# A change to a kernel

A Trainium2 kernel in raw Bass. Each change is traced through the code before it is run; then its result is given, and at the end why.

## The inputs

From the reference program:

~~~python
kernel_name = 'mk_decoder_postln_d2_seqx_r8_72f971'
~~~

The reference program's inputs, by name, type and shape:

~~~text
x: float32 [8, 256, 128]
ctx_1024: float32 [8, 256, 128]
L0_attn_wq: float32 [128, 128]
L0_attn_wk: float32 [128, 128]
L0_attn_wv: float32 [128, 128]
L0_attn_wo: float32 [128, 128]
L0_attn_Aq: float32 [128, 8]
L0_attn_Bq: float32 [8, 128]
L0_attn_Av: float32 [128, 8]
L0_attn_Bv: float32 [8, 128]
L0_xattn_W_Q: float32 [128, 128]
L0_xattn_b_Q: float32 [128]
L0_xattn_W_K: float32 [128, 128]
L0_xattn_b_K: float32 [128]
L0_xattn_W_V: float32 [128, 128]
L0_xattn_b_V: float32 [128]
L0_xattn_W_O: float32 [128, 128]
L0_xattn_b_O: float32 [128]
L0_ffn_weight_q: int8 [128, 128]
L0_ffn_weight_scale: float32 [128]
L0_ffn_bias: float32 [128]
L1_attn_Wq: float32 [128, 128]
L1_attn_Wk: float32 [128, 128]
L1_attn_Wv: float32 [128, 128]
L1_attn_Wb: float32 [128, 4]
L1_attn_conv_q_w: float32 [128, 4]
L1_attn_conv_k_w: float32 [128, 4]
L1_attn_conv_v_w: float32 [128, 4]
L1_attn_fir_short_w: float32 [4, 32, 5]
L1_attn_fir_long_w: float32 [4, 32, 64]
L1_attn_mlp_w1: float32 [144, 128]
L1_attn_mlp_b1: float32 [128]
L1_attn_mlp_w2: float32 [128, 4]
L1_attn_mlp_b2: float32 [4]
L1_attn_log_temp: float32 [4, 1]
L1_attn_o_norm_w: float32 [32]
L1_attn_Wo: float32 [128, 128]
L1_xattn_Wq: float32 [128, 128]
L1_xattn_bq: float32 [128]
L1_xattn_Wk: float32 [128, 128]
L1_xattn_bk: float32 [128]
L1_xattn_Wv: float32 [128, 128]
L1_xattn_bv: float32 [128]
L1_xattn_Wo: float32 [128, 128]
L1_xattn_bo: float32 [128]
L1_ffn_Wg: float32 [128, 16]
L1_ffn_bg: float32 [16]
L1_ffn_bias: float32 [16]
L1_ffn_W1: float32 [16, 128, 256]
L1_ffn_b1: float32 [16, 256]
L1_ffn_W2: float32 [16, 256, 128]
L1_ffn_b2: float32 [16, 128]
~~~

## The kernel

This version passes the check below. Parts that the changes do not touch are left out, as marked.

~~~python
from contextlib import ExitStack
import concourse.bass as bass
import numpy as np
from concourse import mybir
F32 = mybir.dt.float32
BF16 = mybir.dt.bfloat16
I32 = mybir.dt.int32
ACT = mybir.ActivationFunctionType
ALU = mybir.AluOpType
AX = mybir.AxisListType
P = 128
B, S = 8, 256
GB = 2
G = B // GB
T = GB * S
NT = T // P
H, DH = 16, 8
HP, HG = 2, 8
# ... lines 19 to 65 left out
class Turn:
    def __init__(self, eng, loop, start=0):
        self.eng, self.start, self.done = eng, start, {}
        self.tmp = [eng.alloc_register(f"wait_{loop}_{k}") for k in range(4)]
        self.n = 0
        for per in sorted(set(PER.values())):
            self.done[per] = eng.alloc_register(f"done_{loop}_{per}")
            eng.reg_mov(self.done[per], start * per)
    def value(self, per, n):
        self.n += 1
        r = self.tmp[self.n % len(self.tmp)]
        self.eng.reg_add(r, self.done[per], n)
        return r
    def next(self):
        for per, r in self.done.items():
            self.eng.reg_add(r, r, per)
def decoder(nc, A, out):
    ctx = ExitStack()
    with ctx:
# ... lines 85 to 87 left out
        def sem(name):
            name = STEPS[name][0] if name in STEPS else name
            if name not in sems:
                sems[name] = ctx.enter_context(nc.semaphore("s_" + name.replace(".", "_")))
            return sems[name]
        def at(name, i, n, later=0):
            if name not in STEPS:
                return sem(name), i.value(PER[name], n + later * PER[name])
            kind, earlier = STEPS[name]
            return sem(name), i.value(PER[kind], n + earlier + later * PER[kind] + BEFORE.get(kind, 0))
        def stage(kind, prefix, counts):
            for signal, n in counts.items():
                shared = f"{kind}.{signal}"
                STEPS[f"{prefix}.{signal}"] = (shared, PER.get(shared, 0))
                STAGE[f"{prefix}.{signal}"] = n
                PER[shared] = PER.get(shared, 0) + n
        bkA = ctx.enter_context(nc.psum_tensor("bkA", [P, 2, 512], F32))
        bkB = ctx.enter_context(nc.psum_tensor("bkB", [P, 2, 2, 512], F32))
        bkC = ctx.enter_context(nc.psum_tensor("bkC", [P, 512], F32))
# ... lines 107 to 112 stand in the diff
        lora = sb("lora", [8, NLORA])
        ident16 = sb("ident16", [P, P], BF16)
        mask16 = sb("mask16", [P, 2, 2, P], BF16)
# ... lines 116 to 129 left out
        qf = sb("qf", [P, 2, T])
        rt = sb("rt", [P, 2, T])
        part = sb("part", [P, 2, 3, T], BF16)
        resid = sb("resid", [P, 2, T])
        stk = sb("stk", [P, 2, HG, T], BF16)
        vaug = sb("vaug", [P, NT, H, 32])
        oe = sb("oe", [P, 2, 512])
        mx = sb("mx", [P, GB, 2, HP, HG])
# ... lines 138 to 159 left out
        scratch = nc.dram_tensor("stack_scratch", [2, 3 * P, T], BF16, kind="Internal").ap()
        x3_d, v_d, dl_d, sh_d = (nc.dram_tensor(n, [B * S, P], F32, kind="Internal").ap().rearrange("(n p) c -> p n c", p=P)
                                 for n in ("x3_scratch", "v_scratch", "delta_scratch", "short_scratch"))
# ... lines 163 to 169 stand in the diff
                "nmT": 2, "s2": H, "exp": H, "pv": H,
                "ov": UNITS, "ot": UNITS, "rec": UNITS, "o": UNITS, "oT_ps": 1, "oT": 1, "oproj": 1, "y": 1})
        def norm_counts(p, transposed):
            stage("N", p, {"bst": NT, "mv": 6, "root": 1, "r0": 1, "newton": 4, "x": NT})
            if transposed:
                stage("N", p, {"xT_ps": 1, "xT": 1})
        def attention_pe(pe, p, i, q_ready, kvT, rope, causal, bias, keys_of=None):
            if rope:
                pe.wait_ge(*at("P.xT", i, 1))
            else:
                pe.wait_ge(*q_ready)
                nc.tensor.matmul(bkA[:, 0, :], w(f"{p}_q"), xT[:, :], start=True, stop=True).then_inc(sem(f"{p}.proj"), 1)
            for t in range(NT):
                o = bkB[:, 1, 0, t * P:(t + 1) * P]
# ... lines 184 to 187 left out
            if rope:
                pe.wait_ge(*at("P.stk", i, PER["P.stk"]))
            else:
                pe.wait_ge(*at(f"{p}.stk", i, STAGE[f"{p}.stk"]))
                pe.wait_ge(*at(f"{p}.rot", i, 2))
            if keys_of:
                keys_pe(pe, keys_of, i)
            def score_rows(b, j, n):
# ... lines 196 to 205 stand in the diff
                        mm = nc.tensor.matmul(o[:, hh, :], stk[r, 0, g + hh, c0:c0 + P],
                                              stk[r, 1, g + hh, b * S:b * S + kw],
                                              start=hh == 0, stop=not causal and hh == 1, skip_group_check=True)
                    if causal:
                        mm = nc.tensor.matmul(o[:, :, kw - P:kw], ident16[:, :], mask16[:, 0, :, :],
                                              start=False, stop=True, skip_group_check=True)
                    mm.then_inc(sem(f"{p}.s1"), 1)
            def max_rows(b):
                pe.wait_ge(*at(f"{p}.mparts", i, 5 * (b + 1)))
                for qt in range(2):
                    mm = nc.tensor.transpose(bkA16[:, qt * P:(qt + 1) * P],
                                             mx16[:, qt, :, :].rearrange("q a c -> q (a c)"), ident16[:, :])
                mm.then_inc(sem(f"{p}.nmT_ps"), 1)
            def score_cols(b, j, n):
# ... lines 220 to 222 left out
                for kt in range(2):
                    q0 = P if causal and kt else 0
                    for hh in range(2):
                        o = bkB[:, n % 2, kt, hh * (S - q0):(hh + 1) * (S - q0)]
# ... lines 227 to 231 left out
                        mm = nc.tensor.matmul(o, stk[r, 1, g + hh, b * S + kt * P:b * S + (kt + 1) * P],
                                              stk[r, 0, g + hh, b * S + q0:(b + 1) * S],
                                              start=False, stop=not causal and hh == 1, skip_group_check=True)
                    if causal:
                        o = bkB[:, n % 2, kt, 0:2 * (S - q0)].rearrange("k (h q) -> k h q", h=2)[:, :, 0:P]
                        mm = nc.tensor.matmul(o, ident16[:, :], mask16[:, 1, :, :], start=False, stop=True, skip_group_check=True)
                mm.then_inc(sem(f"{p}.s2"), 1)
            def weigh_values(b, j, n):
                hp, g, m = j % 2, j // 2 * 2, n // 4
                pe.wait_ge(*at(f"{p}.exp", i, n + 1))
                if n == 0:
                    pe.wait_ge(*at(f"{p}.v", i, 1))
                if n % 4 == 0 and m >= 2:
                    pe.wait_ge(*at(f"{p}.o", i, m - 1))
                for hh in range(2):
                    c = g % 4 + hh
                    for kt in range(2):
                        q0 = P if causal and kt else 0
                        at0 = kt * 512 + hh * (S - q0)
                        mm = nc.tensor.matmul(unit_bank(m)[32 * c:32 * c + 32, hp * S + q0:(hp + 1) * S],
                                              vaug[:, 2 * b + kt, hp * HG + g + hh, :], pT[:, n % 2, at0:at0 + S - q0],
                                              start=kt == 0, stop=kt == 1, skip_group_check=True)
                mm.then_inc(sem(f"{p}.pv"), 1)
# ... lines 255 to 259 left out
            pairs = H // 2
            for j in range(pairs):
                score_rows(0, j, j)
            if keys_of:
                pe.wait_ge(*at(f"{keys_of}.rot", i, 1))
            for b in range(GB):
# ... lines 266 to 268 left out
                    pe.wait_ge(*at(f"{p}.v", i, 1))
                for j in range(pairs):
                    n = b * pairs + j
# ... lines 272 to 282 stand in the diff
                mm = nc.tensor.transpose(bkD[:, t * P:(t + 1) * P], o_tm[:, t, :, :].rearrange("q h d -> q (h d)"), ident)
            mm.then_inc(sem(f"{p}.oT_ps"), 1)
            pe.wait_ge(*at(f"{p}.oT", i, 1))
            for t in range(NT):
                o = bkA[:, 0, t * P:(t + 1) * P]
# ... lines 288 to 290 left out
            mm.then_inc(sem(f"{p}.oproj"), 1)
        def attention_dve(dve, p, i, rope, causal, bias, keys_of=None):
# ... lines 293 to 298 stand in the diff
                hp, g = j % 2, j // 2 * 2
                for qt in range(2):
                    u = 2 * n + qt
# ... lines 302 to 308 stand in the diff
                dve.wait_ge(*at(f"{p}.max", i, 16 * (b + 1)))
                if b:
# ... lines 311 to 313 left out
                nc.vector.tensor_tensor(mr[:, 0], m, mx16[:, :, :, 0:8], ALU.subtract).then_inc(s, 1)
# ... lines 315 to 317 left out
                nc.vector.tensor_tensor(mr[:, 1], mr[:, 0], mx16[:, :, :, 8:16], ALU.subtract).then_inc(s, 1)
# ... lines 319 to 337 left out
            pairs = H // 2
            for j in range(pairs):
                maxima(0, j, j)
            max_parts(0)
            for j in range(pairs):
                maxima(1, j, j + pairs)
# ... lines 344 to 352 left out
            nc.vector.tensor_tensor(y[:, :, :], bkA[:, 0, :].rearrange("q (t c) -> q t c", t=NT),
                                    (xn if rope else xg)[:, :, :], ALU.add).then_inc(sem(f"{p}.y"), 1)
        def attention_act(act, p, i, rope, causal, keys_of=None):
# ... lines 356 to 362 stand in the diff
                           bkB[:, 1, 0, :].rearrange("k (t h d) -> k t h d", t=NT, h=H)).then_inc(sem(f"{p}.v"), 1)
            if keys_of:
                keys_act(act, keys_of, i, 0)
                keys_act(act, keys_of, i, 1)
            pairs = H // 2
            for b in range(GB):
                act.wait_ge(*at(f"{p}.nmT_ps", i, b + 1))
                if b:
                    act.wait_ge(*at(f"{p}.s2", i, b * pairs))
                nc.scalar.mul(nmT[:, :, :].rearrange("c t q -> c (t q)"), bkA16[:, 0:S], -1.0).then_inc(sem(f"{p}.nmT"), 1)
                for j in range(pairs):
                    n = b * pairs + j
# ... lines 375 to 378 left out
                    nc.scalar.activation(pT[:, n % 2, 0:wd], bkB[:, n % 2, :, :].rearrange("k t c -> k (t c)")[:, 0:wd],
# ... lines 380 to 382 left out
        def keys_pe(pe, p, i):
            nc.tensor.matmul(bkD[:, :], w(f"{p}_k"), cT[:, :], start=True, stop=True).then_inc(sem(f"{p}.proj"), 1)
        def keys_dve(dve, p, i, later=0):
            dve.wait_ge(*at(f"{p}.proj", i, 1, later))
            nc.vector.tensor_scalar(qf[:, 1, :], bkD[:, :], w(f"{p}_bk"), None, ALU.add).then_inc(sem(f"{p}.rot"), 1)
# ... lines 388 to 399 stand in the diff
                nc.gpsimd.tensor_tensor(resid[:, n, :], qf[:, n, :], part[:, n, 0, :], ALU.subtract).then_inc(sem(f"{p}.rest"), 1)
            for n in range(2):
# ... lines 402 to 409 stand in the diff
        def stack_sp(sp, p, i, n, later=0, unused=None):
            waits = [at(f"{p}.scr{n}", i, 16, later)] + ([at(unused, i, H)] if unused else [])
# ... lines 412 to 415 left out
            for a in range(HP):
                for s0, k, j in runs:
                    d0 = 64 * a + DH * s0
# ... lines 419 to 425 stand in the diff
                    "P.scr0": 16, "P.scr1": 16, "P.stk": 18 * 16})
        def start_in_pe(pe, i, later):
            pe.wait_ge(*at("P.in", i, 32, later))
            for t in range(NT):
                nc.tensor.transpose(bkC[:, t * P:(t + 1) * P], xn[:, t, :], ident)
# ... lines 431 to 433 left out
        def start_qk_pe(pe, i, later):
            pe.wait_ge(*at("P.xT", i, 2, later))
            for n, (name, bank) in enumerate((("L0_q", bkA[:, 0, :]), ("L0_qs", bkA[:, 1, :]), ("L0_k", bkC[:, :]), ("L0_ks", bkD[:, :]))):
                nc.tensor.matmul(bank, w(name), xT[:, :], start=True, stop=True).then_inc(sem("P.proj"), 1)
        def start_dve(dve, i, later):
            v3 = lambda a: a.rearrange("p (b s) -> p b s", b=GB)
            for n, banks in enumerate(((bkA[:, 0, :], bkA[:, 1, :]), (bkC[:, :], bkD[:, :]))):
                for x in range(2):
                    dve.wait_ge(*at("P.proj", i, 2 * n + x + 1, later))
                    nc.vector.tensor_tensor(v3(rt[:, x, :]), v3(banks[x]),
                                            w(("rope_c", "rope_s")[x]).rearrange("p (o s) -> p o s", o=1).to_broadcast([P, GB, S]),
                                            ALU.mult).then_inc(sem("P.rot"), 1)
                dve.wait_ge(*at("P.rot", i, 3 * n + 2, later))
                nc.vector.tensor_tensor(qf[:, n, :], rt[:, 0, :], rt[:, 1, :], ALU.add).then_inc(sem("P.rot"), 1)
                if n == 0:
                    dve.wait_ge(*at("P.rot", i, 3, later))
        def start_act(act, i, later):
            act.wait_ge(*at("P.T_ps", i, 1, later))
            nc.scalar.copy(xT[:, :], bkC[:, :]).then_inc(sem("P.xT"), 1)
            nc.scalar.copy(cT[:, :], bkD[:, :]).then_inc(sem("P.xT"), 1)
            for n in range(2):
                act.wait_ge(*at("P.rot", i, 3 * (n + 1), later))
                nc.scalar.copy(part[:, n, 0, :], qf[:, n, :]).then_inc(sem("P.parts"), 1)
            for n in range(2):
                act.wait_ge(*at("P.rest", i, n + 1, later))
                nc.scalar.copy(part[:, n, 1, :], resid[:, n, :]).then_inc(sem("P.parts"), 1)
        def norm_dve(dve, p, i, y_ready):
# ... lines 461 to 466 left out
            nc.vector.tensor_tensor(bdif[:, :], bst[:, :, 1], bst[:, :, 4], ALU.subtract).then_inc(s, 1)
# ... lines 468 to 485 left out
            for t in range(NT):
                nc.vector.tensor_scalar(xg[:, t, :], y[:, t, :], mean[:, t:t + 1], rstd[:, t:t + 1], ALU.subtract, ALU.mult).then_inc(sem(f"{p}.x"), 1)
        def norm_act(act, p, i, dst):
            act.wait_ge(*at(f"{p}.mv", i, 6))
            nc.scalar.activation(root[:, :], var[:, :], ACT.Sqrt, bias=eps_ln[:, :]).then_inc(sem(f"{p}.root"), 1)
            if dst is not None:
                act.wait_ge(*at(f"{p}.xT_ps", i, 1))
                nc.scalar.copy(dst, bkA[:, 1, :].rearrange("c (b s) -> c b s", b=GB)).then_inc(sem(f"{p}.xT"), 1)
# ... lines 494 to 501 left out
        def ffn_dve(dve, i):
# ... lines 503 to 514 left out
            nc.vector.tensor_scalar(xq16[:, :, :], xq[:, :, :], MAGIC, None, ALU.subtract).then_inc(sem("F.xq"), 1)
# ... lines 516 to 541 left out
        NH, DV, BLK = 4, 32, 32
# ... lines 543 to 556 left out
        kT = sb("kT", [P, NT, 2 * P], life=first)
        kz = sb("kz", [P, 2, NH, P], life=first)
        MT = sb("MT", [P, NT, NH, 2 * P], life=first)
# ... lines 560 to 565 left out
        u1 = sb("u1", [P, GB, NH, DV], life=first)
        wT = sb("wT", [P, GB, P], life=first)
        Sbd = sb("Sbd", [P, GB, P], life=first)
        vTp = sb("vTp", [P, GB, SHORT - 1 + S], life=first)
        d_tm = sb("d_tm", [P, GB, 2, P], life=first)
# ... lines 571 to 585 left out
        def delta_pe(pe, i):
# ... lines 587 to 596 left out
            pe.wait_ge(*at("P.rot", i, 6, 1))
# ... lines 598 to 617 left out
            for t in range(NT):
                if t >= 2:
                    pe.wait_ge(*at("D.trc", i, t - 1))
                for n, a in enumerate((kb[:, t, :, :], qkn[:, t, 0:NH, :])):
                    mm = nc.tensor.transpose(bkA[:, t % 2, n * P:(n + 1) * P], a.rearrange("q h d -> q (h d)"), ident)
                mm.then_inc(sem("D.tr"), 1)
            for t in range(NT):
# ... lines 625 to 628 left out
                for h in range(NH):
                    mm = nc.tensor.matmul(bkB[:, t % 2, h // 2, h % 2 * 2 * P:(h % 2 + 1) * 2 * P], kz[:, t % 2, h, :], kT[:, t, :],
# ... lines 631 to 652 left out
            for t in range(NT):
                for h in range(NH):
                    mm = nc.tensor.matmul(bkB[:, t // 2, t % 2, h * P:(h + 1) * P], Cm[:, 1, t * NH + h, :], LT[:, t * NH + h, :],
                                          start=True, stop=True)
                mm.then_inc(sem("D.g"), 1)
            for n in range(NU):
                for b in range(GB):
# ... lines 660 to 670 left out
            for b in range(GB):
# ... lines 672 to 674 left out
            for b in range(GB):
                mm = nc.tensor.transpose(bkC[:, b * P:(b + 1) * P], uz[:, 2 * b + 1, 1, :, :].rearrange("q h d -> q (h d)"), ident)
            mm.then_inc(sem("D.state"), 1)
            for b in range(GB):
                for h in range(NH):
                    mm = nc.tensor.matmul(bkB[:, 0, 0, b * P + h * DV:b * P + (h + 1) * DV], MT[:, 2 * b, h, P:2 * P], uz[:, 2 * b, 0, h, :],
                                          start=True, stop=True, skip_group_check=True)
            mm.then_inc(sem("D.o"), 1)
            pe.wait_ge(*at("D.Sbd", i, 1))
            pe.wait_ge(*at("D.uz", i, 3))
            for b in range(GB):
                mm = nc.tensor.matmul(bkD[:, b * P:(b + 1) * P], wT[:, b, :], Sbd[:, b, :], start=True, stop=True)
            mm.then_inc(sem("D.state"), 1)
            pe.wait_ge(*at("D.zz", i, 2 * (NU - 1) + 1))
            for b in range(GB):
                nc.tensor.matmul(bkB[:, 0, 1, b * P:(b + 1) * P], kT[:, 2 * b + 1, P:2 * P], Sbd[:, b, :],
                                 start=True, stop=False, skip_group_check=True)
                for h in range(NH):
                    mm = nc.tensor.matmul(bkB[:, 0, 1, b * P + h * DV:b * P + (h + 1) * DV], MT[:, 2 * b + 1, h, P:2 * P], u1[:, b, h, :],
                                          start=False, stop=True, skip_group_check=True)
            mm.then_inc(sem("D.o"), 1)
        def delta_sp(sp, k, i):
            tiles = bass.ds(k * NT, NT)
            start_sp(sp, i, 1)
            for src, dst, ready in ((qkv[:, :, 2 * P:3 * P], v_d, at("D.silu", i, 1)), (xg[:, :, :], x3_d, at("n2.x", i, NT)),
                                    (sh_tm[:, :, :], sh_d, at("D.shc", i, 1)),
                                    (d_tm[:, :, :, :].rearrange("p b s c -> p (b s) c"), dl_d, at("D.oc", i, 2))):
                sp.wait_ge(*ready)
                sp.dma_start(dst[:, tiles, :], src).then_inc(sem("free"), 16)
        def delta_act(act, i):
# ... lines 705 to 708 left out
            nc.scalar.activation(qkv[:, :, :].rearrange("p (a b) c -> p a b c", a=2), bkB[:, :, :, 0:3 * P], ACT.Silu).then_inc(sem("D.silu"), 1)
            act.wait_ge(*at("D.vT", i, 1))
            nc.scalar.copy(vTp[:, :, SHORT - 1:], bkC[:, :].rearrange("c (b s) -> c b s", b=GB)).then_inc(sem("D.vTc"), 1)
            act.wait_ge(*at("D.ss", i, 1))
            nc.scalar.activation(ssr[:, :], ss[:, :], ACT.Sqrt, bias=eps_l2[:, :]).then_inc(sem("D.root"), 1)
            for t in range(NT):
                act.wait_ge(*at("D.tr", i, t + 2))
                nc.scalar.copy(kT[:, t, :], bkA[:, t % 2, 0:2 * P]).then_inc(sem("D.trc"), 1)
# ... lines 717 to 728 left out
            for t in (2, 3):
                act.wait_ge(*at("D.g", i, t + 1))
                nc.scalar.copy(LT[:, t * NH:(t + 1) * NH, :], bkB[:, t // 2, t % 2, :].rearrange("p (h c) -> p h c", h=NH)).then_inc(sem("D.expA"), 1)
            for b in range(GB):
# ... lines 733 to 735 left out
            nc.scalar.copy(wT[:, :, :], bkC[:, 0:GB * P].rearrange("p (b c) -> p b c", b=GB)).then_inc(sem("D.uz"), 1)
        def delta_pool(pool, k, i):
            split_pool(pool, "P", i, 1)
            pool.wait_ge(*at("D.silu", i, 1))
            qk = qkv[:, :, 0:2 * P].rearrange("p t (h d) -> p t h d", d=DV)
            nc.gpsimd.tensor_tensor(sq[:, :, :, :], qk, qk, ALU.mult).then_inc(sem("D.sq"), 1)
            bb = beta[:, :].rearrange("p (t h o) -> p t h o", h=NH, o=1).to_broadcast([P, NT, NH, DV])
            pool.wait_ge(*at("D.beta", i, 2))
            nc.gpsimd.tensor_tensor(vb, qkv[:, :, 2 * P:3 * P].rearrange("p t (h d) -> p t h d", d=DV), bb, ALU.mult).then_inc(sem("D.vkb"), 1)
            pool.wait_ge(*at("D.qkn", i, 1))
            nc.gpsimd.tensor_tensor(kb, qkn[:, :, NH:2 * NH, :], bb, ALU.mult).then_inc(sem("D.vkb"), 1)
            A = MT[:, :, :, 0:P].rearrange("p t h c -> p (t h) c")
            def masked(out, name, done):
                nc.gpsimd.tensor_tensor(out, A, dw(name).rearrange("p (o c) -> p o c", o=1).to_broadcast([P, NT * NH, P]),
                                        ALU.mult).then_inc(done, 1)
# ... lines 751 to 756 left out
        def delta_dve(dve, k, i):
# ... lines 758 to 776 left out
            nc.vector.tensor_tensor(qkn[:, :, :, :], qkv[:, :, 0:2 * P].rearrange("p t (h d) -> p t h d", d=DV),
                                    rn[:, :].rearrange("p (t h o) -> p t h o", t=NT, o=1).to_broadcast([P, NT, 2 * NH, DV]),
# ... lines 779 to 781 left out
            for t in range(NT + 2):
                if t < NT:
# ... lines 784 to 787 left out
                    for h in range(NH):
                        r = slice(DV * h, DV * (h + 1))
                        nc.vector.tensor_copy(kz[r, t % 2, h, :], bkC[r, t * P:(t + 1) * P]).then_inc(sem("D.kz"), 1)
                if t >= 2:
                    dve.wait_ge(*at("D.gram", i, t - 1))
                    nc.vector.tensor_tensor(MT[:, t - 2, :, :], bkB[:, t % 2, :, :].rearrange("p a (b c) -> p (a b) c", b=2),
# ... lines 794 to 796 left out
            nc.vector.tensor_tensor(Cm[:, 0, :, :], MT[:, :, :, 0:P].rearrange("p t h c -> p (t h) c"),
                                    dw("level0").rearrange("p (o c) -> p o c", o=1).to_broadcast([P, NT * NH, P]),
                                    ALU.mult).then_inc(sem("D.msk"), 1)
            for l in range(LEVELS):
                for a in range(2):
# ... lines 802 to 807 left out
                    nc.vector.tensor_tensor(Tc[:, half(a), :], prev, new, ALU.subtract).then_inc(sem("D.tc"), 1)
# ... lines 809 to 820 left out
            for t in (0, 1):
                dve.wait_ge(*at("D.g", i, t + 1))
                nc.vector.tensor_copy(LT[:, t * NH:(t + 1) * NH, :], bkB[:, t // 2, t % 2, :].rearrange("p (h c) -> p h c", h=NH)).then_inc(sem("D.expD"), 1)
            for n in range(NU - 1):
                for b in range(GB):
                    dve.wait_ge(*at("D.mmZ", i, 2 * n + b + 1))
                    nc.vector.tensor_tensor(qkv[:, 2 * b:2 * b + 2, 0:2 * P],
                                            vkb[:, 2 * b:2 * b + 2, :, :, :].rearrange("p t a h d -> p t (a h d)"),
                                            bkA[:, b, :].rearrange("p (t c) -> p t c", t=2), ALU.subtract).then_inc(sem("D.zz"), 1)
            dve.wait_ge(*at("D.state", i, 1))
            nc.vector.tensor_tensor(Sbd[:, :, :], bkD[:, 0:GB * P].rearrange("p (b c) -> p b c", b=GB),
                                    dw("heads").rearrange("p (o c) -> p o c", o=1).to_broadcast([P, GB, P]),
                                    ALU.mult).then_inc(sem("D.Sbd"), 1)
            dve.wait_ge(*at("D.o", i, 1))
            nc.vector.tensor_copy(d_tm[:, :, 0, :], bkB[:, 0, 0, 0:GB * P].rearrange("p (b c) -> p b c", b=GB)).then_inc(sem("D.oc"), 1)
            dve.wait_ge(*at("D.state", i, 3))
            nc.vector.tensor_tensor(u1[:, :, :, :], uz[:, :, 0, :, :].rearrange("p (b s) h d -> p s b h d", s=2)[:, 1],
                                    bkD[:, 0:GB * P].rearrange("p (b h d) -> p b h d", b=GB, h=NH), ALU.subtract).then_inc(sem("D.zz"), 1)
            dve.wait_ge(*at("D.o", i, 2))
            nc.vector.tensor_copy(d_tm[:, :, 1, :], bkB[:, 0, 1, 0:GB * P].rearrange("p (b c) -> p b c", b=GB)).then_inc(sem("D.oc"), 1)
        attention_counts("L0", True)
        attention_counts("X0", False)
        for n, transposed in (("n0", True), ("n1", False), ("n2", True)):
            norm_counts(n, transposed)
        stage("N", "D", {"root": 1, "r0": 1, "newton": 4})
# ... lines 846 to 848 left out
        x_view = A["x"].rearrange("(n p) c -> p n c", p=P)
        c_view = A["ctx"].rearrange("(n p) c -> p n c", p=P)
        out_view = out.rearrange("(n p) c -> p n c", p=P)
        @block.sync
        def _(sp):
            for n in range(4):
                sp.dma_start(DW[32 * n:32 * n + 32, :], A["DW"][32 * n:32 * n + 32, :]).then_inc(sem("free"), 16)
            sp.dma_start(lora[:, :], A["lora"]).then_inc(s_lora, 16)
            sp.dma_start(rows[:, :], A["rows"]).then_inc(s_rows, 16)
            sp.dma_start(W[:, :], A["W"]).then_inc(s_w, 16)
            sp.dma_start(conv_bc[:, :, :], A["conv"]).then_inc(sem("load_DW"), 16)
            sp.dma_start(Wqkv[:, :], A["Wqkv"]).then_inc(sem("load_DW"), 16)
            sp.dma_start(ffn_wi[:, :], A["ffn_w"]).then_inc(s_wi, 16)
            sp.dma_start(xn[:, :, :], x_view[:, 0:NT, :]).then_inc(sem("P.in"), 16)
            sp.dma_start(cg[:, :, :], c_view[:, 0:NT, :]).then_inc(sem("P.in"), 16)
# ... lines 864 to 875 stand in the diff
            sp.wait_ge(sem("free"), 64 * (G + 1))
            sp.wait_ge(sem("P.stk"), PER["P.stk"] * (G + 1))
        @block.gpsimd
        def _(pool):
# ... lines 880 to 888 left out
            nc.gpsimd.memset(kz[:, :, :, :], 0.0).then_inc(s_memset, 1)
            pool.wait_ge(sem("free"), 64)
# ... lines 891 to 898 stand in the diff
        @block.vector
        def _(dve):
# ... lines 901 to 908 left out
            for n, name in enumerate(("L0_q", "L0_qs", "L0_v")):
                nc.vector.scalar_tensor_tensor(out=w(name), in0=bkA[:, 0, n * P:(n + 1) * P], scalar=LORA_SCALE,
# ... lines 911 to 915 left out
            dve.wait_ge(sem("free"), 64)
            i = Turn(dve, "first")
            start_dve(dve, i, 0)
            with dve.Fori(0, G) as k:
                attention_dve(dve, "L0", i, True, True, False, "X0")
                dve.wait_ge(*at("free", i, 64))
                norm_dve(dve, "n0", i, at("L0.y", i, 1))
                attention_dve(dve, "X0", i, False, False, True)
                norm_dve(dve, "n1", i, at("X0.y", i, 1))
# ... lines 925 to 929 left out
        def _(act):
# ... lines 931 to 933 left out
            with act.Fori(0, G) as k:
                attention_act(act, "L0", i, True, True, "X0")
                norm_act(act, "n0", i, xT[:, :].rearrange("c (b s) -> c b s", b=GB))
                attention_act(act, "X0", i, False, False)
# ... lines 938 to 943 left out
        def _(pe):
            pe.wait_ge(s_lora, 16)
            for n, a in enumerate((0, 0, 1)):
                mm = nc.tensor.matmul(bkA[:, 0, n * P:(n + 1) * P], lora[:, a * P:(a + 1) * P],
# ... lines 948 to 952 left out
            pe.wait_ge(sem("free"), 64)
# ... lines 954 to 957 left out
            with pe.Fori(0, G) as k:
                attention_pe(pe, "L0", i, None, xT, True, True, False, "X0")
                norm_pe(pe, "n0", i)
                attention_pe(pe, "X0", i, at("n0.xT", i, 1), cT, False, False, True)
# ... lines 962 to 1014 left out
        def _(dve):
# ... lines 1016 to 1024 left out
            def results(k, u):
                dve.wait_ge(*at("L.fir", i, u + 1))
                nc.vector.tensor_scalar(LL[:, :, bass.ds(k * 2 * FC + u * FH, FH)],
                                        bkB[0:G * NT, u % 2, :, :].rearrange("n a (c j) -> n j (a c)", j=P), 1.0, None, ALU.mult).then_inc(sem("L.ll"), 1)
# ... lines 1029 to 1100 left out
        def newton(dve, name, i, var, eps, r0_, a_, b_, out_, later=0):
# ... lines 1102 to 1115 left out
        def front_dve(dve, i, e, later):
            x4 = X4[:, :, :, :].rearrange("p t s (h d) -> p (t s h) d", d=DV)
            if e == 1:
# ... lines 1119 to 1121 left out
                nc.vector.tensor_scalar(gmean[:, :], gs1[:, :], 1.0 / DV, None, ALU.mult).then_inc(sem("G.mean"), 1)
                nc.vector.tensor_scalar(stat(0), tsh(gs1), 1.0 / DV, None, ALU.mult).then_inc(sem("G.st"), 1)
            if e == 3:
# ... lines 1125 to 1128 left out
                nc.vector.tensor_scalar(stat(2), tsh(gsa), 1.0 / DV, None, ALU.mult).then_inc(sem("G.st"), 1)
            if e == 7:
                dve.wait_ge(*at("G.xsq", i, 1, later))
                nc.vector.tensor_reduce(gss[:, :], xc[:, :, :, :].rearrange("p t s (h d) -> p (t s h) d", d=DV), AX.X, ALU.add).then_inc(sem("G.ssq"), 1)
                dve.wait_ge(*at("G.ssq", i, 1, later))
                dve.wait_ge(*at("G.q", i, 1, later))
                nc.vector.tensor_scalar(stat(1), tsh(gss), 1.0 / DV, None, ALU.mult).then_inc(sem("G.st"), 1)
# ... lines 1136 to 1138 left out
            if e == 10:
                keys_dve(dve, "X1", i, later)
# ... lines 1141 to 1147 left out
        def front_act(act, i, e, later):
# ... lines 1149 to 1160 left out
            if e == 12:
                keys_act(act, "X1", i, 0, later)
            if e == 14:
                keys_act(act, "X1", i, 1, later)
            if e == 15:
                act.wait_ge(*at("G.stT_ps", i, 1, later))
                nc.scalar.copy(stT[:, :], bkD[:, :]).then_inc(sem("G.stT"), 1)
        def front_pool(pool, i, later):
# ... lines 1169 to 1175 stand in the diff
                for t in range(NT):
                    mm = nc.tensor.transpose(bkD[:, t * P:(t + 1) * P], xn[:, t, :], ident)
                mm.then_inc(sem("G.T_ps"), 1)
# ... lines 1179 to 1183 left out
            if e == 9:
                pe.wait_ge(*at("G.T", i, 2, later))
                keys_pe(pe, "X1", i)
            if e == 13:
                pe.wait_ge(*at("X1.rot", i, 1, later))
# ... lines 1189 to 1193 left out
        def gate_dve(dve, i):
# ... lines 1195 to 1198 left out
            nc.vector.tensor_tensor(f3(la), bkC[:, 0:NS].rearrange("p (t m) -> p t m", t=NT), hb(mw("b2")), ALU.add).then_inc(s, 1)
# ... lines 1200 to 1204 left out
            nc.vector.tensor_tensor(lc[:, :, :], lb[:, :, :], col(lm[:, :]).to_broadcast([P, NT * NH, 4]), ALU.subtract).then_inc(s, 1)
# ... lines 1206 to 1224 left out
            nc.vector.tensor_scalar(ovv[:, :], oss[:, :], 1.0 / DV, LN_EPS, ALU.mult, ALU.add).then_inc(sem("G.oss"), 1)
# ... lines 1226 to 1230 left out
            nc.vector.tensor_tensor(heads(on1[:, :, :]), heads(og[:, :, :]), col(orr[:, :]).to_broadcast([P, NT * NH, DV]), ALU.mult).then_inc(sem("G.on"), 1)
# ... lines 1232 to 1234 left out
            nc.vector.tensor_tensor(y[:, :, :], bkA[:, 0, :].rearrange("q (t c) -> q t c", t=NT), xn[:, :, :], ALU.add).then_inc(sem("O.y"), 1)
        def mix(eng, t):
            p = pr[:, t * NH:(t + 1) * NH, :].rearrange("p h (s o) -> p s h o", o=1).to_broadcast([P, 4, NH, DV])
            return eng.tensor_tensor(xm[:, t, :, :].rearrange("p s (h d) -> p s h d", d=DV),
                                     X4[:, t, :, :].rearrange("p s (h d) -> p s h d", d=DV), p, ALU.mult)
# ... lines 1240 to 1242 left out
        def gate_act(act, i):
            for h in range(NH):
                act.wait_ge(*at("G.h1", i, h + 1))
                nc.scalar.activation(h1T[:, h, :], bkB[:, h // 2, h % 2, :], ACT.Gelu, bias=mw("mlp_b1")).then_inc(sem("G.gelu"), 1)
# ... lines 1247 to 1276 left out
        def experts_dve(dve, i, last):
# ... lines 1278 to 1289 left out
            nc.vector.tensor_tensor(rd[:, :], rmx[:, :, 1], rmx[:, :, 0], ALU.subtract).then_inc(s, 1)
# ... lines 1291 to 1310 left out
            nc.vector.tensor_tensor(cres[:, :, :], cw[:, :, :], cp[:, :, 0, :], ALU.subtract).then_inc(s, 1)
# ... lines 1312 to 1314 left out
            nc.vector.tensor_tensor(cp[:, :, 2, :], cres[:, :, :], cp[:, :, 1, :], ALU.subtract).then_inc(s, 1)
# ... lines 1316 to 1327 left out
        def experts_act(act, i, last):
# ... lines 1329 to 1348 left out
            nc.scalar.copy(oT[:, :], bkC[:, :]).then_inc(sem("M.oT"), 1)
        def experts_pe(pe, i, last):
# ... lines 1351 to 1354 left out
            def up(e):
                for f in range(HID):
# ... lines 1357 to 1359 left out
                    nc.tensor.matmul(bkB[:, e % 2, f, :], MW[:, c:c + P], xT[:, :], start=True, stop=True).then_inc(sem("M.up"), 1)
            def spread(e):
                if e >= 2:
                    pe.wait_ge(*at("M.h", i, e - 1))
                nc.tensor.matmul(bkA[:, e % 2, :], pick16[0:3 * NE, e:e + 1].to_broadcast([3 * NE, P]), cpT[:, :],
                                 start=True, stop=True).then_inc(sem("M.bc"), 1)
            def down(e):
                pe.wait_ge(*at("M.h", i, e + 1))
                for f in range(HID):
                    c = MAT["W2"][0] + (e * HID + f) * P
                    mm = nc.tensor.matmul(bkC[:, :], MW[:, c:c + P], hT[:, e % 2, f, :], start=False, stop=e == NE - 1 and f == HID - 1,
# ... lines 1371 to 1380 left out
            nc.tensor.matmul(bkC[:, :], MW[0:NE, MAT["eb2"][0]:MAT["eb2"][1]], cwT[:, :], start=True, stop=False, skip_group_check=True)
# ... lines 1382 to 1402 left out
        def _(sp):
            experts_from = MAT["W1"][0]
            sp.dma_start(MW[:, 0:experts_from], A["MW"][:, 0:experts_from]).then_inc(sem("load_MW"), 16)
            front_sp(sp, slice(0, NT))
            for n in range(4):
# ... lines 1408 to 1422 stand in the diff
            with sp.Fori(0, G - 1) as k:
                turn(k, False)
# ... lines 1425 to 1428 left out
        def _(pool):
            nc.gpsimd.memset(st[:, :, :, :], 0.0).then_inc(sem("st_zero"), 1)
            i = Turn(pool, "second")
# ... lines 1432 to 1438 stand in the diff
                turn(False)
                i.next()
            turn(True)
        @block.vector
        def _(dve):
# ... lines 1444 to 1450 left out
            def turn(last):
# ... lines 1452 to 1454 left out
                attention_dve(dve, "X1", i, False, True, True)
                norm_dve(dve, "n4", i, at("X1.y", i, 1))
# ... lines 1457 to 1463 left out
        def _(act):
# ... lines 1465 to 1469 left out
            def turn(last):
                gate_act(act, i)
                norm_act(act, "n3", i, xT[:, :].rearrange("c (b s) -> c b s", b=GB))
                attention_act(act, "X1", i, False, True)
                norm_act(act, "n4", i, xT[:, :].rearrange("c (b s) -> c b s", b=GB))
# ... lines 1475 to 1481 left out
        def _(pe):
# ... lines 1483 to 1488 left out
            def turn(last):
                gate_pe(pe, i)
                norm_pe(pe, "n3", i)
                attention_pe(pe, "X1", i, at("n3.xT", i, 1), cT, False, True, True)
# ... lines 1493 to 1543 left out
    D = np.zeros((P, DCOLS), np.float32)
# ... lines 1545 to 1585 left out
def kernel(**inputs):
# ... lines 1587 to 1592 left out
    A = {n: nc.dram_tensor("in_" + n, a.shape, _mybir.dt.from_np(a.dtype), kind="ExternalInput").ap()
# ... lines 1594 to 1598 left out
~~~

## The check

Each version is built for the chip and then run in the instruction-level simulator with its race detector on. The run must end, and the outputs must be finite and agree with the reference within bounds. A version can fail by a data race, a semaphore race, a deadlock, NaN or inf, wrong values, a read of memory that it has not written, or a refusal by the build. The simulator fills memory that was never written with NaN and refuses most reads of bytes that still belong to an earlier tile.

## Change 1, to the kernel above

~~~diff
--- before.py
+++ after.py
@@ -107,6 +107,7 @@
         bkD = ctx.enter_context(nc.psum_tensor("bkD", [P, 512], F32))
         bkD16 = bkD[:, :].bitcast(BF16)
         bkA16 = bkA[:, 0, :].bitcast(BF16)
+        rows_bank = lambda b, j, qt: bkB[:, 0, qt, :] if b == 0 and j % 2 else bkA[:, qt, :]
         unit_bank = lambda m: (bkC, bkD)[m % 2]
         W = sb("W", [P, NCOLS])
         rows = sb("rows", [1, NROWS])
@@ -163,7 +164,7 @@
         PER.update({"free": 64})
         def attention_counts(p, rope):
             if not rope:
-                stage("A", p, {"proj": 2, "rot": 2, "parts": 4, "rest": 4, "scr0": 16, "scr1": 16, "stk": 18 * 16})
+                stage("A", p, {"proj": 2, "rot": 2, "parts": 4, "rest": 2, "qrest": 2, "scr0": 16, "scr1": 16, "stk": 18 * 16})
             stage("A", p, {
                 "vproj": 1, "v": 1,
                 "s1": 4 * H // 2, "max": 4 * H // 2, "mparts": 2 * 5, "nmT_ps": 2,
@@ -196,10 +197,10 @@
                 hp, g = j % 2, j // 2 * 2
                 for qt in range(2):
                     kw = P if causal and qt == 0 else S
-                    u = 2 * n + qt
-                    if u >= 2:
-                        pe.wait_ge(*at(f"{p}.max", i, u - 1))
-                    o = bkA[:, u % 2, 0:2 * kw].rearrange("q (h k) -> q h k", h=2)
+                    free = 2 * (n - (1 if b else 2)) + qt + 1
+                    if free > 0:
+                        pe.wait_ge(*at(f"{p}.max", i, free))
+                    o = rows_bank(b, j, qt)[:, 0:2 * kw].rearrange("q (h k) -> q h k", h=2)
                     for hh in range(2):
                         r = slice(64 * hp, 64 * hp + SLOTS * DH)
                         c0 = b * S + qt * P
@@ -272,11 +273,11 @@
                     score_cols(b, j, n)
                     if b + 1 < GB:
                         score_rows(b + 1, j, n + pairs)
-                    if n:
-                        weigh_values((n - 1) // pairs, (n - 1) % pairs, n - 1)
+                    if j:
+                        weigh_values(b, j - 1, n - 1)
                     if n > 4 and n % 4 == 1:
                         unit_rows(n // 4 - 1)
-            weigh_values(GB - 1, pairs - 1, GB * pairs - 1)
+                weigh_values(b, pairs - 1, n)
             unit_rows(UNITS - 1)
             pe.wait_ge(*at(f"{p}.o", i, UNITS))
             for t in range(NT):
@@ -293,6 +294,10 @@
             if not rope:
                 dve.wait_ge(*at(f"{p}.proj", i, 2))
                 nc.vector.tensor_scalar(qf[:, 0, :], bkA[:, 0, :], w(f"{p}_bq"), None, ALU.add).then_inc(sem(f"{p}.rot"), 1)
+                dve.wait_ge(*at(f"{p}.parts", i, 3))
+                nc.vector.tensor_tensor(resid[:, 0, :], qf[:, 0, :], part[:, 0, 0, :], ALU.subtract).then_inc(sem(f"{p}.qrest"), 1)
+                dve.wait_ge(*at(f"{p}.parts", i, 4))
+                nc.vector.tensor_tensor(part[:, 0, 2, :], resid[:, 0, :], part[:, 0, 1, :], ALU.subtract).then_inc(sem(f"{p}.qrest"), 1)
             if keys_of:
                 keys_dve(dve, keys_of, i)
             def maxima(b, j, n):
@@ -302,7 +307,7 @@
                     kw = P if causal and qt == 0 else S
                     dve.wait_ge(*at(f"{p}.s1", i, u + 1))
                     nc.vector.tensor_reduce(mx[:, b, qt, hp, g:g + 2],
-                                            bkA[:, u % 2, 0:2 * kw].rearrange("q (h k) -> q h k", h=2),
+                                            rows_bank(b, j, qt)[:, 0:2 * kw].rearrange("q (h k) -> q h k", h=2),
                                             AX.X, ALU.max).then_inc(sem(f"{p}.max"), 1)
             def max_parts(b):
                 s, m = sem(f"{p}.mparts"), mx[:, b, :, :, :]
@@ -356,7 +361,7 @@
             if not rope:
                 act.wait_ge(*at(f"{p}.rot", i, 2))
                 nc.scalar.copy(part[:, 0, 0, :], qf[:, 0, :]).then_inc(sem(f"{p}.parts"), 1)
-                act.wait_ge(*at(f"{p}.rest", i, 3))
+                act.wait_ge(*at(f"{p}.qrest", i, 1))
                 nc.scalar.copy(part[:, 0, 1, :], resid[:, 0, :]).then_inc(sem(f"{p}.parts"), 1)
             act.wait_ge(*at(f"{p}.vproj", i, 1))
             nc.scalar.copy(vaug[:, :, :, 0:DH],
@@ -388,12 +393,11 @@
         def keys_act(act, p, i, part_n, later=0):
             act.wait_ge(*(at(f"{p}.rest", i, 1, later) if part_n else at(f"{p}.rot", i, 1, later)))
             nc.scalar.copy(part[:, 1, part_n, :], (resid if part_n else qf)[:, 1, :]).then_inc(sem(f"{p}.parts"), 1)
-        def split_one_pool(pool, p, i, n, later=0):
-            done = 2 * (1 - n)
-            pool.wait_ge(*at(f"{p}.parts", i, done + 1, later))
-            nc.gpsimd.tensor_tensor(resid[:, n, :], qf[:, n, :], part[:, n, 0, :], ALU.subtract).then_inc(sem(f"{p}.rest"), 1)
-            pool.wait_ge(*at(f"{p}.parts", i, done + 2, later))
-            nc.gpsimd.tensor_tensor(part[:, n, 2, :], resid[:, n, :], part[:, n, 1, :], ALU.subtract).then_inc(sem(f"{p}.rest"), 1)
+        def keys_pool(pool, p, i, later=0):
+            pool.wait_ge(*at(f"{p}.parts", i, 1, later))
+            nc.gpsimd.tensor_tensor(resid[:, 1, :], qf[:, 1, :], part[:, 1, 0, :], ALU.subtract).then_inc(sem(f"{p}.rest"), 1)
+            pool.wait_ge(*at(f"{p}.parts", i, 2, later))
+            nc.gpsimd.tensor_tensor(part[:, 1, 2, :], resid[:, 1, :], part[:, 1, 1, :], ALU.subtract).then_inc(sem(f"{p}.rest"), 1)
         def split_pool(pool, p, i, later):
             for n in range(2):
                 pool.wait_ge(*at(f"{p}.parts", i, n + 1, later))
@@ -402,8 +406,9 @@
                 pool.wait_ge(*at(f"{p}.parts", i, n + 3, later))
                 pool.wait_ge(*at(f"{p}.rest", i, n + 1, later))
                 nc.gpsimd.tensor_tensor(part[:, n, 2, :], resid[:, n, :], part[:, n, 1, :], ALU.subtract).then_inc(sem(f"{p}.rest"), 1)
-        def scratch_sp(sp, p, i, n, steps, later=0):
-            rest, parts = at(f"{p}.rest", i, steps, later), at(f"{p}.parts", i, steps, later)
+        def scratch_sp(sp, p, i, n, rest, parts, later=0):
+            queries = n == 0 and p != "P"
+            rest, parts = at(f"{p}.{'qrest' if queries else 'rest'}", i, rest, later), at(f"{p}.parts", i, parts, later)
             sp.wait_ge(*rest)
             sp.wait_ge(*parts)
             sp.dma_start(scratch[n].rearrange("(j p) t -> p j t", j=3), part[:, n, :, :]).then_inc(sem(f"{p}.scr{n}"), 16)
@@ -419,7 +424,7 @@
                     sp.dma_start(stk[d0:d0 + DH * k, n, :, :], src[a, DH * j:DH * (j + k), :, :]).then_inc(sem(f"{p}.stk"), 16)
         def start_sp(sp, i, later):
             for n in range(2):
-                scratch_sp(sp, "P", i, n, n + 3, later)
+                scratch_sp(sp, "P", i, n, n + 3, n + 3, later)
             for n in range(2):
                 stack_sp(sp, "P", i, n, later)
         PER.update({"P.in": 32, "P.T_ps": 1, "P.xT": 2, "P.proj": 4, "P.rot": 6, "P.parts": 4, "P.rest": 4,
@@ -864,12 +869,12 @@
             i = Turn(sp, "first")
             start_sp(sp, i, 0)
             with sp.Fori(0, G) as k:
-                scratch_sp(sp, "X0", i, 1, 2)
+                scratch_sp(sp, "X0", i, 1, 2, 2)
                 sp.wait_ge(*at("L0.y", i, 1))
                 sp.dma_start(xn[:, :, :], x_view[:, bass.ds(k * NT + NT, NT), :]).then_inc(sem("P.in"), 16)
                 sp.dma_start(cg[:, :, :], c_view[:, bass.ds(k * NT + NT, NT), :]).then_inc(sem("P.in"), 16)
                 stack_sp(sp, "X0", i, 1, unused="L0.s2")
-                scratch_sp(sp, "X0", i, 0, 4)
+                scratch_sp(sp, "X0", i, 0, 2, 4)
                 stack_sp(sp, "X0", i, 0)
                 delta_sp(sp, k, i)
                 i.next()
@@ -891,8 +896,7 @@
             i = Turn(pool, "first")
             split_pool(pool, "P", i, 0)
             with pool.Fori(0, G) as k:
-                split_one_pool(pool, "X0", i, 1)
-                split_one_pool(pool, "X0", i, 0)
+                keys_pool(pool, "X0", i)
                 ffn_pool(pool, i)
                 delta_pool(pool, k, i)
                 i.next()
@@ -1169,7 +1173,7 @@
             x4 = lambda a: a[:, :, :, :].rearrange("p t s (h d) -> p (t s h) d", d=DV)
             pool.wait_ge(*at("G.mean", i, 1, later))
             nc.gpsimd.tensor_tensor(x4(xc), x4(X4), col(gmean[:, :]).to_broadcast([P, NS, DV]), ALU.subtract).then_inc(sem("G.xc"), 1)
-            split_one_pool(pool, "X1", i, 1, later)
+            keys_pool(pool, "X1", i, later)
         def front_pe(pe, i, e, later):
             if e == 3:
                 pe.wait_ge(*at("src", i, 96, later))
@@ -1408,15 +1412,15 @@
                 r = slice(32 * n, 32 * n + 32)
                 sp.dma_start(MW[r, experts_from:], A["MW"][r, experts_from:]).then_inc(sem("load_experts"), 16)
             i = Turn(sp, "second")
-            scratch_sp(sp, "X1", i, 1, 2)
+            scratch_sp(sp, "X1", i, 1, 2, 2)
             stack_sp(sp, "X1", i, 1)
             def turn(k, last):
-                scratch_sp(sp, "X1", i, 0, 4)
+                scratch_sp(sp, "X1", i, 0, 2, 4)
                 stack_sp(sp, "X1", i, 0)
                 if not last:
                     sp.wait_ge(*at("O.y", i, 1))
                     front_sp(sp, bass.ds(k * NT + NT, NT))
-                    scratch_sp(sp, "X1", i, 1, 2, 1)
+                    scratch_sp(sp, "X1", i, 1, 2, 2, 1)
                     stack_sp(sp, "X1", i, 1, 1, "X1.s2")
                 sp.wait_ge(*at("n5.x", i, NT))
                 sp.dma_start(out_view[:, bass.ds(k * NT, NT) if not last else slice(k * NT, k * NT + NT), :], xg[:, :, :]).then_inc(sem("free2"), 16)
@@ -1432,7 +1436,6 @@
             front_pool(pool, i, 0)
             def turn(last):
                 gate_pool(pool, i)
-                split_one_pool(pool, "X1", i, 0)
                 if not last:
                     front_pool(pool, i, 1)
             with pool.Fori(0, G - 1) as k:
~~~

### Trace

1. The hunks in order.
- `rows_bank` sends row scores of b=0, odd j to `bkB[:, 0, qt, :]` and all others to `bkA[:, qt, :]`.
- Stage A: `rest` falls from 4 to 2 and `qrest` 2 is new.
- `score_rows`: new wait count `free` on `max`, new bank.
- PE main loop: the last `weigh_values` of each b moves to the end of that b.
- `attention_dve`: two subtractions for the query split (`resid[:,0]`, `part[:,0,2]`).
- `maxima`: reads `rows_bank`.
- ACT: waits `qrest` 1.
- `keys_pool` replaces `split_one_pool`; `scratch_sp` takes separate rest and parts counts.
- The SP and Pool callers follow, in both loops.

2. Query split. For X0, ACT makes key parts 1 and 2 during L0, then query copy 3. DVE waits `parts` 3, writes `resid[:,0]` and increments `qrest` to 1. ACT waits `qrest` 1, copies to `part[:,0,1]` and makes `parts` 4. DVE waits 4, which covers its own resid write, since ACT waited on that write's semaphore. It then writes `part[:,0,2]`, `qrest` 2. SP waits `qrest` 2 and `parts` 4. Each step waits only on one already possible, and DVE reaches these lines before it needs any `s1`. There is no cycle. The operands are SBUF tensors starting at partition 0, legal for VectorE.

3. Keys. Pool gives `rest` 1 and 2 from `parts` 1 and 2. SP for n=1 asks `rest` 2, `parts` 2; `keys_act` with part_n=1 asks `rest` 1. The total of 2 matches the stage. In `start_sp`, p is "P", so `queries` is false and the counts stay n+3. The second loop asks X1 queries for `qrest` 2 and `parts` 4, which agrees as well. The definition of BEFORE is left out, so its treatment of the new name is not visible.

4. `free` for b=0. n=0: -3, -2. n=1: -1, 0. n=2: 1, 2, so bkA is reused after the maxima of n=0. n=3: 3, 4, so bkB is reused after those of n=1. n=7: 11+qt+... is 2*5+0+1=11 and 12, the maxima of n=5. Reuse inside b=0 is covered. The first write into each bank has no `max` wait, including n=1 into both banks of `bkB[:, 0]`.

5. `free` for b=1. n=8: 15, 16, past n=6 (13, 14), the last bkA user. n=9: 17, 18, the maxima of n=8. n=15: 29, 30. DVE runs maxima of b=1 after `max_parts(0)`, which needs only b=0 counts, so no cycle appears. ACT reads `bkA16` for nmT before this; the wait that PE places before `score_cols` stands in lines 266 to 268, left out.

6. Weigh order. At n=5, `weigh_values(0,4,4)` comes first, then `unit_rows(0)`. At n=7 come the value matmuls 6 and then 7. At n=8, j=0 and none is issued. At n=9, value matmul 8 waits `o` 1, given after `unit_rows(0)`; then `unit_rows(1)` needs value matmuls 4 to 7, already issued. n=13: value matmul 12 waits `o` 2, whose unit 1 rows went out at n=9. The last, n=15, precedes `unit_rows(UNITS - 1)`. ACT's second nmT waits `s2` 8, issued before. This reorder closes.

7. Who held `bkB[:, 0, qt, :]` before n=1? For X0, those banks held L0 column scores read by exp; PE waited `exp` before every value matmul, so the last reader is finished. For X1 the earlier readers are Gelu activations on bkB; PE waits `n3.xT` first, which follows the O norm chain and so the gate. Both entries close.

8. L0 in turn 0: setup uses bkA in the printed matmuls, and start uses bkA, bkC, bkD. Nothing printed holds bkB. L0 in turn 1 follows `delta_pe` of turn 0. Its last matmuls write `bkB[:, 0, 1, b * P:(b + 1) * P]`, then `mm.then_inc(sem("D.o"), 1)`, value 2. DVE waits `D.o` 2 and runs `nc.vector.tensor_copy(d_tm[:, :, 1, :], bkB[:, 0, 1, 0:GB * P]...)`, raising `D.oc` to 2.

9. Is there a PE wait on that copy before j=1, qt=1? PE's last wait in delta is `D.zz` 2*(NU-1)+1, raised by the `u1` subtraction. The DVE queue puts `D.oc` 1, the read of `bkB[:, 0, 0]`, before it, so qt=0 looks protected. The second copy waits on `D.o` 2, which comes after that PE wait; it is not covered. Next, in turn 1, PE waits `P.xT` 1, issues the value projection into `bkB[:, 1, 0]`, waits `P.stk`, issues `keys_pe` into bkD, and issues n=0 into bkA. n=1, qt=1 has free = 2*(1-2)+1+1 = 0, so it has no wait and writes `bkB[:, 0, 1, 0:512]`.

10. Could `P.stk` carry the order? `delta_sp` calls `start_sp(sp, i, 1)` first, and only later waits `at("D.oc", i, 2)` for the d_tm store. The `P.stk` DMAs are thus issued before SP learns of the copy; they depend on P.rest and P.parts, whose Pool and ACT work does not read D.oc. `P.xT` of the coming turn comes from `start_act`, also ahead of it: PE already waited `P.rot` 6 inside delta. Neither carries it.

11. Did the former code need this? Its units 0 and 1 went to bkA, and unit 2 waited `max` 1, which DVE raises only after its D.oc copy. `score_cols` reached `bkB[:, 0]` after the maxima chain. The new bank comes under PE's hand before any DVE increment of turn 1. The Trainium skill's PSUM page says a TensorE write and a VectorE read on one bank and quadrant at once are a collision, and its rule is to semaphore-guard PSUM by bank and quadrant. Lines 184 to 187 and the tail of the PE loop are left out; a wait there would be the only rescue.

12. Weighing. The split, counts, reorder and later bank reuse hold on the printed lines. The one open place is L0, turn 1, b=0, j=1, qt=1: PE's write to `bkB[:, 0, 1]` against DVE's second `D.oc` copy, ordered by no printed wait. The forecast is a data race found there, ahead of any value comparison.

Verdict before the run: it fails with a data race (chance of passing: 14 in 100).

### Result

The version failed with a data race.

~~~text
PsumBankConflict: PSUM bank conflict (core 0): PE WRITE(bkB) and the earlier DVE READ(bkB) both use PSUM bank 3, partitions 0-31, and nothing orders them: the earlier instruction is DVE instruction #302 and engine PE is only synchronized with DVE instructions through #301.
Prior Instruction I-1167 : DVE TensorCopy wait:S[s_D_o]>=R[DVE_wait_first_2] out=[dt.float32@d_tm_set+128:[[512, 128], [256, 2], [1, 128]]] in=[dt.float32@bkB_set+512:[[2048, 128], [1, 256]]]  update:S[s_D_oc]++1
Current Instruction I-1645 :  PE Matmult out=[dt.float32@bkB_set+512:[[2048, 128], [1, 256]]] in=[dt.bfloat16@stk_set+528384:[[8192, 48], [1, 256]], dt.bfloat16@stk_set+524416:[[8192, 48], [1, 128]]] start_tensor_calc=True stop_tensor_calc=False tile_size=(64, 128) tile_position=(64, 0) 
~~~

## Trying a fix

Steps 8 to 10 found it: DVE #302 is the `D.oc` copy from `bkB[:, 0, 1]`, bank 3; I-1645 is L0's row-score matmul there, with PE synchronized only through #301, the `u1` subtraction. `delta_pe` must end by waiting for `D.oc` 2, covering both copies.

~~~diff
--- before.py
+++ after.py
@@ -699,4 +699,5 @@
                                           start=False, stop=True, skip_group_check=True)
             mm.then_inc(sem("D.o"), 1)
+            pe.wait_ge(*at("D.oc", i, 2))
         def delta_sp(sp, k, i):
             tiles = bass.ds(k * NT, NT)
~~~

The wait stands after the matmuls that raise `D.o` to 2, which is all the second copy still needs, so it closes no cycle. SP already uses the same count, and every turn, the last included, raises it. PE then enters the next L0 with both copies done. The remaining risk is a second conflict on left-out lines or in the `qrest` bookkeeping, hidden so far; the printed X0 and X1 paths look ordered. Chance of passing: 85 in 100.

The patched version passed the check.

The run confirms that the wait at the end of `delta_pe` closes the conflict and reveals no second one; the patched version was not run on a chip. It cures the fault. "must end" is too strong: any PE wait on that copy after the matmuls that raise `D.o` to 2 and before L0's n=1, qt=1 write would do. The chosen place also orders L0's value projection, `keys_pe` and n=0 scores after the copy, which this fault does not require.

## Why change 1 failed

The rule is in the Trainium skill's PSUM page: two engines that use one bank and quadrant need a semaphore between them. Before the change, L0's unit 2 waited for `max` 1, which DVE raises after the copy in its in-order queue, and `score_cols` came later still. On a chip, the unordered pair is exposed to a collision error or wrong data; whether the two accesses would overlap in time is not shown.

The trace in hindsight. The trace's forecast was right, and steps 9 to 11 decided it: their wait counts, the order of the DVE queue and the missing carrier all hold.

Step 10 rested partly on where `start_act` is called and on the left-out lines of `stack_sp`. Step 11 named lines 184 to 187 and the tail of the PE loop as a possible rescue. The message settles both doubts. Step 5's guard on the nmT read and step 3's treatment of BEFORE stay unseen; the patched version leaves both untouched and passes.

To carry over. When a change moves a write to another PSUM bank, find the last access to that bank and quadrant by each other engine, in the previous turn of the loop too, and check that semaphores order the new write after that very access, not only after the instruction just ahead of it.
